# A change to a kernel

A Trainium2 kernel in raw Bass. Each change is traced through the code before it is run; then its result is given, and at the end why.

## The inputs

From the reference program:

~~~python
kernel_name = 'mk_seq_preln_d1_jaxref_r4_e9fa6a'
~~~

The reference program's inputs, by name, type and shape:

~~~text
L0_attn_x: float32 [2, 2048, 256]
L0_attn_Wq: float32 [256, 256]
L0_attn_bq: float32 [256]
L0_attn_Wk: float32 [256, 256]
L0_attn_bk: float32 [256]
L0_attn_Wv: float32 [256, 256]
L0_attn_bv: float32 [256]
L0_attn_Wo: float32 [256, 256]
L0_attn_bo: float32 [256]
L0_ffn_rW1: float32 [256, 512]
L0_ffn_rb1: float32 [512]
L0_ffn_rW2: float32 [512, 4]
L0_ffn_rb2: float32 [4]
L0_ffn_We1: float32 [4, 256, 1024]
L0_ffn_be1: float32 [4, 1024]
L0_ffn_We2: float32 [4, 1024, 256]
L0_ffn_be2: float32 [4, 256]
~~~

## The kernel

This version passes the check below. Parts that the changes do not touch are left out, as marked.

~~~python
from contextlib import ExitStack
import numpy as np
import concourse.bass as bass
from concourse import mybir
F32 = mybir.dt.float32
F32R = mybir.dt.float32r
BF16 = mybir.dt.bfloat16
ALU = mybir.AluOpType
ACT = mybir.ActivationFunctionType
AXIS = mybir.AxisListType
I32 = mybir.dt.int32
U32 = mybir.dt.uint32
P = 128
BATCH, SEQ, DIM = 2, 2048, 256
HEADS = 16
HD = DIM // HEADS
TOKENS = BATCH * SEQ
TILES = TOKENS // P
BT = 4
BLOCK = BT * P
BLOCKS = TOKENS // BLOCK
BPS = SEQ // BLOCK
ST = SEQ // P
KD = DIM // P
NHEADS = BATCH * HEADS
EXPERTS, HIDDEN, RHID = 4, 1024, 512
MH = HIDDEN // P
MR = RHID // P
JUMP, LOCAL_STRENGTH, WINDOW, EPS = 0.6, 0.4, 3, 1e-10
# ... lines 30 to 32 left out
STACK = HD * len(Q_ROWS)
SROWS = STACK + PIECES
ROW_TILES = 2
ROW_TILE = P // ROW_TILES
SPLIT = SEQ // ROW_TILES
STACK_ROWS = ROW_TILE + SROWS
STACK_DMAS = 2 * ROW_TILES * len(Q_ROWS)
WIN = P + 2 * WINDOW
BAND = BT * WIN + 2 * WINDOW
LOOK = 21
SHIFT_AT = 12
QUAD = 32
PER_TOKEN = 2
SLOTS = 512
ST_TILES = SLOTS // P
HALF_TILE = SLOTS // 2
REGION = TOKENS
XS_ROWS = EXPERTS * REGION + SLOTS
GATE_AT, ID_AT, ROW = DIM, DIM + EXPERTS, DIM + 8
CHUNK = 512
W_CHUNKS = 2 * DIM * HIDDEN // (P * CHUNK)
STEPS = TOKENS // HALF_TILE
HALF_TILES = PER_TOKEN * TOKENS // HALF_TILE + EXPERTS - 1
EARLY = PER_TOKEN * SEQ // SLOTS - EXPERTS + 1
SINGLES = EXPERTS + (HALF_TILES - EXPERTS) % 2
LATE = (HALF_TILES - SINGLES) // 2 - EARLY
PAIRS = EARLY + LATE
MOE_TILES = PAIRS + SINGLES
TILE_COL = list(range(EARLY))
for single in range(SINGLES):
    TILE_COL += range(EARLY + single * LATE // SINGLES, EARLY + (single + 1) * LATE // SINGLES)
    TILE_COL.append(PAIRS + single)
TILE_BT = [BT if col < PAIRS else BT // 2 for col in TILE_COL]
BT_UPTO = [sum(TILE_BT[:n]) for n in range(MOE_TILES + 1)]
def ds(start, size):
    return bass.ds(start, size)
def twice(engine, pairs, body):
    with engine.Fori(0, pairs - 1) as i:
        body(i, False)
    body(pairs - 1, True)
def wait_apart(engine, count, sem, value, held, held_value):
    if isinstance(value, int):
        engine.wait_ge(sem, value)
    else:
        engine.reg_mov(count, value)
        engine.wait_ge(held, held_value)
        engine.wait_ge(sem, count)
def load_stack(sp, dram, which, rows, stack, n, split, signal):
    for h in range(ROW_TILES):
        toks = slice(h * SPLIT, (h + 1) * SPLIT) if split else slice(0, SEQ)
        for j, c in enumerate(rows):
            row = h * ROW_TILE + j * HD
            sp.dma_start(stack[row:row + HD, :].bitcast(F32),
                         dram["qk_pieces"][which, ds(n, 1), :, c, toks].squeeze(0)).then_inc(signal, 16)
def load_max(sp, dram, q_stack, k_stack, n, signal):
    load_stack(sp, dram, 0, Q_ROWS, q_stack, n, False, signal)
    load_stack(sp, dram, 1, K_ROWS, k_stack, n, True, signal)
def load_score(sp, dram, q_stack, k_stack, n, signal):
    load_stack(sp, dram, 0, Q_ROWS, q_stack, n, True, signal)
    load_stack(sp, dram, 1, K_ROWS, k_stack, n, False, signal)
def mix_heads(nc, keep, out, i, m):
    b, kt = i // BPS, (i % BPS) * BT
    band, o, v = keep["band"], *(keep[n].rearrange("p b t h d -> p b t (h d)")[:, b, :, m * P:(m + 1) * P] for n in "ov")
    for t in range(BT):
        nc.tensor.matmul(out[:, t * P:(t + 1) * P], o[:, kt + t, :], keep["jump"][:], start=t == 0, stop=False)
    for t in range(BT):
        q0, q1 = max(0, t * P - WINDOW), min(BLOCK, (t + 1) * P + WINDOW)
# ... lines 100 to 109 stand in the diff
    def sem(name):
        return ctx.enter_context(nc.semaphore(name))
    x_sb, v_sb, ident, max_q, max_k = (keep[n] for n in ("x", "v", "ident", "max_q0", "max_k0"))
    w = {"q": sb("w_q", [P, KD, DIM]), "k": sb("w_k", [P, KD, DIM]), "v": keep["w_v"]}
    bias_v, xnT = keep["bias_v"], keep["xnT"]
    bias_qk = sb("bias_qk", [P, 2, KD])
    half = sb("half", [P, BT])
    stats = [sb(f"stats{u}", [P, BT, 6]) for u in range(2)]
    mv = [sb(f"mv{u}", [P, BT, 2]) for u in range(2)]
    var = [sb(f"var{u}", [P, BT]) for u in range(2)]
    rstd = [sb(f"rstd{u}", [P, BT]) for u in range(2)]
    xn = [sb(f"xn{u}", [P, BT, DIM]) for u in range(2)]
    pieces = [sb(f"pieces{u}", [P, 2, KD, PIECES, BLOCK], F32R) for u in range(2)]
    psum = keep["psum"]
    ps_t = psum[:, 0:2, :]
    ps_qk = [psum[:, 4 + j, :] for j in range(2 * KD)]
    QK = 2 * KD
    ident_in, weights_in, pool_set = sem("ident_in"), sem("weights_in"), sem("pool_set")
    biases_in = keep["biases_in"]
    x_in = [sem(f"x_in{u}") for u in range(2)]
    stats_done, mv_done, var_ready, rstd_ready = sem("stats_done"), sem("mv_done"), sem("var_ready"), sem("rstd_ready")
    xn_ready, t_ready, xnT_ready = sem("xn_ready"), sem("t_ready"), keep["xnT_ready"]
    qk_ready, piece_hi, piece_lo = sem("qk_ready"), sem("piece_hi"), keep["piece_lo"]
    stored, first_stack = keep["stored"], keep["first_stack"]
    pairs = BLOCKS // 2
    def peeled(engine, body):
        body(0, True, False)
        with engine.Fori(1, pairs - 1) as i:
            body(i, False, False)
        body(pairs - 1, False, True)
    @block.sync
    def _(sp):
        def load_x(n, u):
            sp.dma_start(x_sb[:, ds(n * BT, BT), :],
                         dram["x"].rearrange("(n p) f -> p n f", p=P)[:, ds(n * BT, BT), :]).then_inc(x_in[u], 16)
        def load_w(n, signal):
            sp.dma_start(w[n][:], dram[f"w{n}T"].rearrange("(k p) n -> p k n", p=P)).then_inc(signal, 16)
        load_x(0, 0)
        sp.dma_start(ident[:], dram["ident"]).then_inc(ident_in, 16)
        load_w("q", weights_in)
        load_x(1, 1)
        load_w("k", weights_in)
        for dst, src in ((bias_qk[:, 0, :], dram["bq"]), (bias_qk[:, 1, :], dram["bk"]),
                         (bias_v[:], dram["bv"].rearrange("(o f) -> o f", o=1).partition_broadcast(P)),
                         (keep["jump"][:], dram["jump"])):
            sp.dma_start(dst, src).then_inc(biases_in, 16)
        load_w("v", biases_in)
        with sp.Fori(1, pairs) as i:
            for u in range(2):
                sp.wait_ge(x_in[u], 16 * i)
                load_x(2 * i + u, u)
        for seq in range(BATCH):
            with sp.Fori(seq * BPS // 2, (seq + 1) * BPS // 2) as i:
                for u in range(2):
                    n = 2 * i + u
                    for qk in range(2):
                        for m in range(KD):
                            sp.wait_ge(piece_lo, QK * n + 2 * qk + m + 1)
                            head = seq * HEADS + m * (HEADS // KD)
                            dst = dram["qk_pieces"][qk, head:head + HEADS // KD, :, :, ds((n % BPS) * BLOCK, BLOCK)]
                            sp.dma_start(dst.rearrange("h d c t -> (h d) c t"),
                                         pieces[u][:, qk, m, :, :].bitcast(F32)).then_inc(stored[u], 16)
            for u in range(2):
                sp.wait_ge(stored[u], 16 * QK * (seq + 1) * BPS // 2)
            if seq == 0:
                load_max(sp, dram, max_q, max_k, 0, first_stack)
    @block.gpsimd
    def _(pool):
        nc.gpsimd.memset(half[:], -0.5).then_inc(pool_set, 1)
        nc.gpsimd.memset(v_sb[:, :, 0], 0.0).then_inc(pool_set, 1)
        nc.gpsimd.memset(v_sb[:, :, ST + 1], 0.0).then_inc(pool_set, 1)
# ... lines 181 to 281 left out
def attend(nc, ctx, dram, keep, block):
    def sb(name, shape, dt=F32):
        return ctx.enter_context(nc.sbuf_tensor(name, shape, dt))
    def sem(name):
        return ctx.enter_context(nc.semaphore(name))
    x_sb, v_sb, o_sb, ident = (keep[n] for n in ("x", "v", "o", "ident"))
# ... lines 288 to 292 left out
    w_v, bias_v, xnT = keep["w_v"], keep["bias_v"], keep["xnT"]
    w_r1 = sb("w_r1", [P, KD, RHID])
    bias_o = sb("bias_o", [P, DIM])
    v_ones = [sb(f"v_ones{u}", [P, ST, QUAD]) for u in range(2)]
    probs = [sb(f"probs{c}", [P, SEQ]) for c in range(2)]
    heads_sb = sb("heads_sb", [P, BLOCK])
    heads_tok = sb("heads_tok", [P, BLOCK])
    part_max, neg_max, shift, shift_row = (keep[n] for n in ("part_max", "neg_max", "shift", "shift_row"))
    inv_sum = sb("inv_sum", [P, ST])
    w_raw = sb("w_raw", [P, CHUNK])
    w_pair = sb("w_pair", [P, 2, CHUNK], F32R)
# ... lines 304 to 309 left out
    CH = BPS
    CHUNKS = (0, 2, 1, 3)
# ... lines 312 to 314 left out
    def unit(n, kb, c, ends=False):
        after = (kb > HEADS_AT + 1) + (kb > SHIFT_AT + 1 and not ends)
# ... lines 317 to 321 left out
    def count_of(at):
        return at[0] + at[1] + 1
    def bank_of(at):
        return ps_s[at[1] % RING]
    SHIFT_DMAS = PIECES * ROW_TILES
    PARTS = 2
# ... lines 328 to 334 left out
        keep[n] for n in ("biases_in", "xnT_ready", "piece_lo", "stored", "first_stack"))
# ... lines 336 to 338 left out
    v_in = sem("v_in")
# ... lines 340 to 348 left out
    pairs = NHEADS // 2
# ... lines 350 to 362 left out
    def v_tiles(b, vb):
        return v_sb[:, ds(b // BPS, 1), ds(1 + (b % BPS) * BT + 2 * vb, 2), :, :].squeeze(1)
    @block.sync
    def _(sp):
# ... lines 367 to 376 left out
        for dst, src in ((w_o[:], dram["woT"].rearrange("(k p) n -> p k n", p=P)),
                         (w_r1[:], dram["rW1"].rearrange("(k p) n -> p k n", p=P)),
                         (w_r2[:], dram["rW2"].rearrange("(k p) n -> p k n", p=P)),
                         (b_r1[:], dram["rb1"]),
                         (bias_o[:], dram["bo"].rearrange("(o f) -> o f", o=1).partition_broadcast(P))):
            sp.dma_start(dst, src).then_inc(route_in, 16)
        sp.wait_ge(first_copied, 1)
        load_shift(0)
        sp.dma_start(keep["band"][:], dram["band"][0]).then_inc(keep["band_in"], 16)
        def load_chunk(n):
            sp.dma_start(w_raw[:], dram["we"][ds(n, 1)].squeeze(0)).then_inc(w_in, 16)
        def store_chunk(n):
            sp.wait_ge(w_lo, n + 1)
            sp.dma_start(dram["w_split"][ds(n, 1)].squeeze(0), w_pair[:].bitcast(F32)).then_inc(w_stored, 16)
        def pad_slots(n):
            sp.dma_start(dram["xs"][ds(n * SLOTS, SLOTS), :], dram["pads"]).then_inc(pads_in, 16)
        pad_slots(NHEADS)
        sp.dma_start(dram["out"][TOKENS:, :], dram["pads"][:, 0:DIM]).then_inc(pads_in, 16)
        load_chunk(0)
        def body(i, last):
            for u in range(2):
                n = 2 * i + u
                if not last:
                    sp.wait_ge(m_ready, 2 * ST * (n + 1))
                    load_max(sp, dram, max_q[u], max_k[u], n + 2, max_in[u])
                pad_slots(n)
                store_chunk(n)
                if not (last and u):
                    load_chunk(n + 1)
                if not (last and u):
                    sp.wait_ge(exp_done, count_of(shift_unit(n)))
                    load_shift(1 - u)
                if not last:
                    sp.wait_ge(s_ready, count_of(unit(n, ST - 1, CH - 1)))
                    load_score(sp, dram, score_q[u], score_k[u], n + 2, score_in[u])
        twice(sp, pairs, body)
    @block.gpsimd
    def _(pool):
        for u in range(2):
            pool.wait_ge(stored[u], 16 * QK * BLOCKS // 2)
        pool.wait_ge(biases_in, 16 * 5)
        for u in range(2):
            for h in range(ROW_TILES):
                row = h * ROW_TILE
                nc.gpsimd.memset(score_k[u][row + QUAD:row + SROWS, :].bitcast(F32), 1.0).then_inc(ones_set, 1)
                pool.wait_ge(ones_set, ROW_TILES * u + h + 1)
        for u in range(2):
            nc.gpsimd.memset(v_ones[u][:], 1.0).then_inc(ones_set, 1)
            pool.wait_ge(ones_set, SCORE_ONES + u + 1)
        nc.gpsimd.memset(heads_sb[:], 1.0).then_inc(o_copied, 1)
        pool.wait_ge(o_copied, 1)
        def stage(n, u):
            nc.gpsimd.tensor_copy(v_ones[u][:, :, 0:HD], v_sb[:, n // HEADS, 1:ST + 1, n % HEADS, :]
                                  ).then_inc(v_in, 1)
        def add_bias(b):
            for vb in range(VB):
                pool.wait_ge(v_copied, VB * b + vb + 1)
                nc.gpsimd.tensor_tensor(v_tiles(b, vb), v_tiles(b, vb),
                                        bias_v[:].rearrange("p (o h d) -> p o h d", o=1, d=HD)
                                        .broadcast_to([P, 2, HEADS, HD]), ALU.add).then_inc(v_biased, 1)
        with pool.Fori(0, BPS) as b:
            add_bias(b)
        pool.wait_ge(v_biased, VB * BPS)
        stage(0, 0)
        pool.wait_ge(v_in, 1)
        stage(1, 1)
# ... lines 443 to 448 stand in the diff
        nc.gpsimd.tensor_tensor(w_r1_lo[:], w_r1[:], w_r1_hi[:].bitcast(F32), ALU.subtract).then_inc(route_split, 1)
        pool.wait_ge(route_split, 2)
        nc.gpsimd.tensor_tensor(x_sb[:], x_sb[:], bias_o[:].unsqueeze(1).broadcast_to([P, TILES, DIM]),
                                ALU.add).then_inc(route_split, 1)
        pool.wait_ge(route_split, 3)
        def split_shift(m):
            pool.wait_ge(shift_step, m + 1)
            if m == 1:
                pool.wait_ge(first_tr, 1)
            elif m > 1:
                pool.wait_ge(s_ready, count_of(shift_unit(m - 2)))
            nc.gpsimd.tensor_copy(shift[:, 0, :], neg_max[:]).then_inc(shift_hi, 1)
            pool.wait_ge(shift_hi, m + 1)
            nc.gpsimd.tensor_tensor(shift[:, 1, :], neg_max[:], shift[:, 0, :].bitcast(F32), ALU.subtract
                                    ).then_inc(shift_ready, 1)
        def normalise(n):
            tok = heads_tok[:].rearrange("p (c b e) -> p c b e", c=BT, b=BPS)
            inv = inv_sum[:].rearrange("p (c b) -> p c b", c=BT)
            pool.wait_ge(inv_ready, n + 1)
            out = o_sb[:, (n - 1) // HEADS, :, (n - 1) % HEADS, :] if n > 0 else keep["spare"]
            out = out.rearrange("p (b c) d -> p c b d", c=BT)
            nc.gpsimd.tensor_tensor(out, tok[:, :, :, 0:HD], inv.unsqueeze(3).broadcast_to([P, BT, BPS, HD]),
                                    ALU.mult).then_inc(tok_used, 1)
        def split_chunk(n):
            pool.wait_ge(w_in, 16 * (n + 1))
            pool.wait_ge(w_stored, 16 * (n + 1))
            nc.gpsimd.tensor_copy(w_pair[:, 0, :], w_raw[:]).then_inc(w_hi, 1)
            pool.wait_ge(w_hi, n + 1)
            nc.gpsimd.tensor_tensor(w_pair[:, 1, :], w_raw[:], w_pair[:, 0, :].bitcast(F32), ALU.subtract
                                    ).then_inc(w_lo, 1)
        pool.sem_inc(w_stored, 16)
        for n in range(NHEADS):
            split_chunk(n)
            normalise(n)
            if n + 1 < NHEADS:
                split_shift(n + 1)
            if n + 2 < NHEADS:
# ... lines 486 to 491 stand in the diff
        def maxima(g, t):
            for p in range(2):
                dve.wait_ge(m_ready, 2 * g + p + 1)
                nc.vector.tensor_reduce(part_max[:, t, p:p + 1], ps_m[p].rearrange("q b f -> q (b f)"),
                                        axis=AXIS.X, op=ALU.max).then_inc(m_read, 1)
        def split_shift(m):
            dve.wait_ge(m_read, 2 * ST * (m + 1))
            if not isinstance(m, int) or m > 0:
                dve.wait_ge(shift_ready, m)
            nc.vector.tensor_reduce(neg_max[:], part_max[:], axis=AXIS.X, op=ALU.max, negate=True
                                    ).then_inc(shift_step, 1)
            dve.wait_ge(shift_step, m + 1)
        def invert(n):
            tok = heads_tok[:].rearrange("p (c b e) -> p c b e", c=BT, b=BPS)
            inv = inv_sum[:].rearrange("p (c b) -> p c b", c=BT)
            dve.wait_ge(exp_done, count_of(heads_unit(n)))
            nc.vector.reciprocal(inv, tok[:, :, :, HD]).then_inc(inv_ready, 1)
        for t in range(ST):
            maxima(t, t)
        split_shift(0)
        dve.wait_ge(shift_step, 1)
        nc.vector.tensor_copy(shift[:, 0, :], neg_max[:]).then_inc(shift_hi, 1)
        dve.wait_ge(shift_hi, 1)
        nc.vector.tensor_tensor(shift[:, 1, :], neg_max[:], shift[:, 0, :].bitcast(F32), ALU.subtract
                                ).then_inc(shift_ready, 1)
        for t in range(LOOK - ST):
            maxima(ST + t, t)
        def body(i, last):
            for u in range(2):
                n = 2 * i + u
                for kb in range(ST):
                    ahead = kb + LOOK - ST
                    if not (last and u + ahead // ST > 0):
                        maxima(ST * (n + 1) + ahead, ahead % ST)
                    if kb == HEADS_AT + 1:
                        invert(n)
                    if ahead == ST - 1 and not (last and u):
                        split_shift(n + 1)
        twice(dve, pairs, body)
        dve.wait_ge(last_copied, 1)
        tok = heads_tok[:].rearrange("p (c b e) -> p c b e", c=BT, b=BPS)
        nc.vector.reciprocal(inv_sum[:].rearrange("p (c b) -> p c b", c=BT), tok[:, :, :, HD]).then_inc(inv_ready, 1)
    @block.scalar
    def _(act):
        act.sem_inc(pv_done, PV_OPEN)
        def exp(n, kb, c, ends):
            at, chunk = unit(n, kb, c, ends), CHUNKS[c]
            if c == 0:
                act.wait_ge(pv_done, ST * n + kb - 1 + PV_OPEN)
            act.wait_ge(s_ready, count_of(at))
            nc.scalar.activation(probs[kb % 2][:, chunk * BLOCK:(chunk + 1) * BLOCK], bank_of(at), ACT.Exp,
                                 scale=float(HD) ** -0.5).then_inc(exp_done, 1)
        def copy_shift(at):
            act.wait_ge(s_ready, count_of(at))
            nc.scalar.activation(shift_row[:], bank_of(at)[0:PIECES * ST, 0:P], ACT.Copy).then_inc(exp_done, 1)
        def copy_tok(n):
            if not isinstance(n, int) or n > 0:
                act.wait_ge(tok_used, n)
            act.wait_ge(s_ready, count_of(heads_unit(n)))
            nc.scalar.activation(heads_tok[:], bank_of(heads_unit(n)), ACT.Copy).then_inc(exp_done, 1)
        def copy_o(n):
            act.wait_ge(pv_done, ST * (n + 1) + PV_OPEN)
            nc.scalar.activation(heads_sb[:], ps_o, ACT.Copy).then_inc(o_copied, 1)
        def copy_v(b, vb, bank):
            act.wait_ge(v_ready, VB * b + vb + 1)
            nc.scalar.activation(v_tiles(b, vb), bank.rearrange("p (t h d) -> p t h d", t=2, d=HD), ACT.Copy
# ... lines 558 to 570 left out
        def body(i, last):
            for u in range(2):
                n = 2 * i + u
                ends = last and u == 1
                for kb in range(ST):
                    nxt = (n, kb + 1) if kb < ST - 1 else (n + 1, 0)
                    more = not (ends and kb == ST - 1)
                    for c in range(CH):
                        if more:
                            exp(*nxt, c, ends)
# ... lines 581 to 584 left out
                    if kb == SHIFT_AT and not ends:
# ... lines 586 to 589 left out
        act.wait_ge(tok_used, NHEADS)
        nc.scalar.activation(heads_tok[:], ps_tr, ACT.Copy).then_inc(last_copied, 1)
    @block.tensor
    def _(pe):
        count = pe.alloc_register("attend_count")
        def maxima(g, t, u, p):
            if not isinstance(g, int) or g > 0:
                pe.wait_ge(m_read, 2 * g + p - 1)
            for h in (1, 0):
                rows = slice(h * ROW_TILE, h * ROW_TILE + STACK)
                last = nc.tensor.matmul(ps_m[p][:, h, :], max_q[u][rows, t * P:(t + 1) * P],
                                        max_k[u][rows, p * BLOCK:(p + 1) * BLOCK], start=True, stop=True)
            last.then_inc(m_ready, 1)
        def wait_bank(at):
            if not isinstance(at[0], int) or at[0] + at[1] >= RING:
                pe.wait_ge(exp_done, at[0] + at[1] - RING + 1)
        def scores(n, kb, u, c, ends):
            at = unit(n, kb, c, ends)
            wait_bank(at)
            h, part = CHUNKS[c] // ROW_TILES, CHUNKS[c] % ROW_TILES
            rows = slice(h * ROW_TILE, h * ROW_TILE + SROWS)
            nc.tensor.matmul(bank_of(at), score_k[u][rows, kb * P:(kb + 1) * P],
                             score_q[u][rows, part * BLOCK:(part + 1) * BLOCK], start=True, stop=True
                             ).then_inc(s_ready, 1)
        def values(n, kb, u, part, ends):
            if part == 0:
                pe.wait_ge(exp_done, count_of(unit(n, kb, CH - 1, ends)))
                if kb == 0:
                    pe.wait_ge(o_copied, n + 1)
            at = part * BLOCK // PARTS
            for j in range(BPS):
                last = nc.tensor.matmul(ps_o[QUAD * j:QUAD * (j + 1), at:at + BLOCK // PARTS], v_ones[u][:, kb, :],
                                        probs[kb % 2][:, j * BLOCK + at:j * BLOCK + at + BLOCK // PARTS],
# ... lines 623 to 631 left out
        def project_v(r, t):
# ... lines 633 to 636 left out
            for k in range(KD):
                last = nc.tensor.matmul(ps_v[r][:, t * DIM:(t + 1) * DIM], xnT[:, b, k, toks], w_v[:, k, :],
                                        start=k == 0, stop=k == KD - 1)
            if t == 1:
                last.then_inc(v_ready, 1)
        pe.wait_ge(biases_in, 16 * 5)
        pe.wait_ge(xnT_ready, BLOCKS)
        for vt in range(V_AHEAD):
            project_v(vt // 2, vt % 2)
        pe.wait_ge(piece_lo, QK * BLOCKS)
        pe.wait_ge(first_stack, 16 * STACK_DMAS)
        for t in range(LOOK):
            if t == ST:
                pe.wait_ge(ones_set, POOL_SET)
                pe.wait_ge(max_in[1], 16 * STACK_DMAS)
            for p in range(2):
                half = 2 * t + p
                if half == SHIFT_HALF:
                    pe.wait_ge(shift_ready, 1)
                    transpose_shift(ps_shift).then_inc(first_tr, 1)
                maxima(t, t % ST, t // ST, p)
                if half == FIRST_SCORES:
                    pe.wait_ge(v_copied, BANKS - 1)
                    pe.wait_ge(score_in[0], 16 * STACK_DMAS)
                    pe.wait_ge(shift_in[0], 16 * SHIFT_DMAS)
                if half >= FIRST_SCORES:
                    scores(0, 0, 0, half - FIRST_SCORES, False)
                for vt in range(v_tiles_before(half), v_tiles_before(half + 1)):
                    project_v(vt // 2, vt % 2)
        pe.wait_ge(v_copied, BANKS)
        def body(i, last):
            for u in range(2):
                n = 2 * i + u
                ends = last and u == 1
                pe.wait_ge(v_in, n + 1)
                for kb in range(ST):
                    ahead = kb + LOOK - ST
                    g, mu = ST * (n + 1) + ahead, (u + 1 + ahead // ST) % 2
                    more_maxima = not (last and u + ahead // ST > 0)
                    more_scores = not (last and u == 1 and kb == ST - 1)
                    nxt = (n, kb + 1, u) if kb < ST - 1 else (n + 1, 0, 1 - u)
                    if ahead == ST and more_maxima:
                        pe.wait_ge(max_in[mu], 16 * STACK_DMAS * (i + 1 + u))
                    if kb == ST - 1 and more_scores:
                        pe.wait_ge(score_in[1 - u], 16 * STACK_DMAS * (i + 1 + u))
                        pe.wait_ge(shift_in[1 - u], 16 * SHIFT_DMAS * (i + 1 + u))
                    if more_scores:
                        scores(*nxt, 0, ends)
                    if more_maxima:
                        maxima(g, ahead % ST, mu, 0)
                    if more_scores:
                        scores(*nxt, 1, ends)
                    values(n, kb, u, 0, ends)
                    if more_scores:
                        scores(*nxt, 2, ends)
                    if more_maxima:
                        maxima(g, ahead % ST, mu, 1)
                    if more_scores:
                        scores(*nxt, 3, ends)
                    values(n, kb, u, 1, ends)
                    if kb == HEADS_AT:
                        wait_bank(heads_unit(n))
                        pe.wait_ge(o_copied, n + 1)
                        transpose_heads(bank_of(heads_unit(n))).then_inc(s_ready, 1)
                    if kb == SHIFT_AT and not ends:
                        wait_bank(shift_unit(n))
                        wait_apart(pe, count, shift_ready, n + 2, ones_set, POOL_SET)
                        transpose_shift(bank_of(shift_unit(n))[0:PIECES * ST, 0:P]).then_inc(s_ready, 1)
        twice(pe, pairs, body)
# ... lines 706 to 711 stand in the diff
        mix_heads(nc, keep, psum[:, 5, :], 0, 1).then_inc(keep["a_ready"][1], 1)
def route_and_experts(nc, ctx, dram, keep, block):
    def sb(name, shape, dt=F32):
        return ctx.enter_context(nc.sbuf_tensor(name, shape, dt))
    def sem(name):
        return ctx.enter_context(nc.semaphore(name))
    x_sb, v_sb, o_sb, ident, jump = (keep[n] for n in ("x", "v", "o", "ident", "jump"))
    w_o, w_r1_hi, w_r1_lo, w_r2, b_r1 = (keep[n] for n in ("w_o", "w_r1_hi", "w_r1_lo", "w_r2", "b_r1"))
    chosen, table = keep["chosen"], keep["table"]
    XROWS = 4
    band = keep["band"]
    half = sb("half_route", [P, BT])
    attnT = sb("attnT", [P, KD, BLOCK])
    stats = sb("stats_route", [P, BT, 6])
    mv = sb("mv_route", [P, BT, 2])
    var = sb("var_route", [P, BT])
    rstd = sb("rstd_route", [P, BT])
    xrow = [sb(f"xrow{u}", [P, BT, ROW]) for u in range(XROWS)]
    xT_hi, xT_lo = (sb(n, [P, KD, BLOCK], F32R) for n in ("route_xT_hi", "route_xT_lo"))
    rh = sb("rh", [P, MR, BLOCK])
    logitsT = sb("logitsT", [P, BLOCK])
    b_r2 = sb("b_r2", [P, EXPERTS])
    before = sb("before", [P, 2, EXPERTS, EXPERTS])
    numbers = sb("numbers", [P, 2 * EXPERTS + STEPS + 2 * PAIRS + SINGLES])
    ids = sb("ids", [P, TILES])
    counting = sb("counting", [P, 2, P])
    cuts = np.cumsum([0, EXPERTS, STEPS, PAIRS, EXPERTS, PAIRS, SINGLES])
    regions, half_steps, tile_at, expert_at, tile_slots, half_slots = (
        numbers[:, int(a):int(b)] for a, b in zip(cuts, cuts[1:]))
    odd_steps, even_steps = half_steps[:, 1::2], half_steps[:, 2::2]
    logits = sb("logits", [P, BT, EXPERTS])
    top = sb("top", [P, BT])
    below_top = sb("below_top", [P, BT, EXPERTS])
    prob = sb("prob", [P, BT, EXPERTS])
    beaten = sb("beaten", [P, BT, EXPERTS, EXPERTS])
    level = sb("level", [P, BT, EXPERTS, EXPERTS])
    rank = sb("rank", [P, BT, EXPERTS])
    mask = sb("mask", [P, BT, EXPERTS])
    pick = sb("pick", [P, PER_TOKEN, BT, EXPERTS])
    place = sb("place", [P, BT, EXPERTS])
    free_slot = sb("free_slot", [P, EXPERTS])
    picked = sb("picked", [P, PER_TOKEN, BT, EXPERTS])
    slot = sb("slot", [P, PER_TOKEN, BT])
    slot_at = [sb(f"slot_at{u}", [P, PER_TOKEN * BT], U32) for u in range(2)]
    count = sb("count", [P, EXPERTS])
    over = sb("over", [P, EXPERTS, STEPS])
    pairs_of = sb("pairs_of", [P, EXPERTS])
    halves_of = sb("halves_of", [P, EXPERTS])
    earlier = sb("earlier", [P, EXPERTS, EXPERTS])
    first_pair = sb("first_pair", [P, EXPERTS])
    first_half = sb("first_half", [P, EXPERTS])
    reached = sb("reached", [P, PAIRS, EXPERTS + 1])
    shift_of = sb("shift_of", [P, EXPERTS])
    by_expert = sb("by_expert", [P, PAIRS, EXPERTS])
    start_of = sb("start_of", [P, PAIRS])
    expert_of = sb("expert_of", [P, PAIRS])
    psum = keep["psum"]
    ps_a = [psum[:, 4, :], psum[:, 5, :]]
    ps_w = psum[:, 2:4, :]
    ps_t = psum[:, 0:2, :]
    ps_r = [psum[:, 6, :], psum[:, 7, :]]
    CELLS = BT * EXPERTS
    ps_place, ps_total = ps_a[0][:, 0:CELLS], ps_a[0][:, CELLS:CELLS + EXPERTS]
    half_set, consts_in = sem("half_set"), sem("route_consts_in")
    band_in, a_ready = keep["band_in"], keep["a_ready"]
    a_copied = [sem(f"a_copied{m}") for m in range(KD)]
# ... lines 778 to 795 left out
    ends = np.cumsum([0, BT * ROW, BT * ROW, SLOTS, SLOTS, MH + DIM, MH + DIM])
    xs0, xs1, h0, h1, biases0, biases1 = (x_at[:, int(a):int(b)] for a, b in zip(ends, ends[1:]))
    xs = [part.rearrange("p (t f) -> p t f", f=ROW) for part in (xs0, xs1)]
    h, biases = [h0, h1], [biases0, biases1]
    y = [x_sb[:, HALF * BT:HALF * BT + BT, :], attnT[:].rearrange("p k (a f) -> p (k a) f", f=DIM)]
    h_hi = [sb(f"h_hi{c}", [P, SLOTS], F32R)[:] for c in range(HALVES)]
    h_lo = [sb(f"h_lo{c}", [P, SLOTS], F32R)[:] for c in range(HALVES)]
    xT_hi0 = keep["w_end"][:, 0:KD * SLOTS].rearrange("p (k n) -> p k n", k=KD)
# ... lines 804 to 822 left out
        sem(n) for n in ("h_ready", "gelu_done", "h_hi_ready", "h_lo_ready", "h_used"))
    y_read, y_gated, out_stored = (sem(n) for n in ("y_read", "y_gated", "out_stored"))
    W1 = W_CHUNKS // 2
# ... lines 826 to 828 left out
    def _(sp):
        def all_partitions(name, pattern):
            return dram[name].rearrange(pattern, o=1).partition_broadcast(P)
        def load_band(i):
            sp.wait_ge(a_ready[KD - 1], i)
            sp.dma_start(band[:], dram["band"][i % BPS]).then_inc(band_in, 16)
# ... lines 835 to 847 left out
        def load_tile(i):
# ... lines 849 to 872 left out
            sp.dma_start(w[u][:, 0:W1].bitcast(F32),
                         dram["w_split"][ds(expert * W_CHUNKS, W1)].rearrange("c p s f -> p c s f")
# ... lines 875 to 882 left out
            sp.dma_start(w[u][:, W1:].bitcast(F32),
                         dram["w_split"][ds(expert * W_CHUNKS + W1, W_CHUNKS - W1)].rearrange("c p s f -> p c s f")
# ... lines 885 to 894 left out
    def _(pool):
# ... lines 896 to 902 left out
        def scatter(i):
            if i == 0:
                pool.wait_ge(keep["pads_in"], 16 * (NHEADS + 2))
            pool.wait_ge(slot_ready, i + 1)
            for c in range(PER_TOKEN):
                for t in range(BT):
                    at = slot_at[i % 2][:, c * BT + t:c * BT + t + 1]
                    nc.gpsimd.indirect_dma_start(dram["xs"], bass.IndirectOffsetOnAxis(ap=at, axis=0),
# ... lines 911 to 918 left out
        def store_rows(i):
# ... lines 920 to 928 left out
            for t in range(TILE_BT[i]):
                nc.gpsimd.indirect_dma_start(dram["out"],
                                             bass.IndirectOffsetOnAxis(ap=token[i % TOKEN_SETS][:, t:t + 1], axis=0),
# ... lines 932 to 996 left out
    def _(dve):
# ... lines 998 to 1104 left out
        def normalise(i):
# ... lines 1106 to 1127 left out
            for t in range(BT):
                last = nc.vector.tensor_scalar(row[:, t, 0:DIM], x_sb[:, i * BT + t, :],
# ... lines 1130 to 1157 left out
        def add_bias(i):
# ... lines 1159 to 1164 left out
            nc.vector.tensor_tensor(y[u][:, 0:bt, :], ps_y[u].rearrange("p b (t f) -> p (b t) f", f=DIM)[:, 0:bt, :],
                                    biases[u][:, MH:].unsqueeze(1).broadcast_to([P, bt, DIM]), ALU.add
                                    ).then_inc(y_read, 1)
        def weigh_rows(i):
# ... lines 1169 to 1171 left out
            nc.vector.tensor_tensor(y[u][:, 0:bt, :], y[u][:, 0:bt, :],
                                    gate[u][:, 0:bt].unsqueeze(2).broadcast_to([P, bt, DIM]), ALU.mult
# ... lines 1174 to 1219 left out
    def _(pe):
# ... lines 1221 to 1227 left out
        def projection(i):
# ... lines 1229 to 1232 left out
            for t in range(BT):
                for k in range(KD):
                    last = nc.tensor.matmul(ps_w[:, t // 2, (t % 2) * DIM:(t % 2 + 1) * DIM],
# ... lines 1236 to 1300 left out
        def hidden(i, m):
# ... lines 1302 to 1308 left out
            at, n = (m % 4) * P, TILE_BT[i] * P
            terms = [(c, xx, k) for c, xx in ((0, hi), (0, lo), (1, hi)) for k in range(KD)]
            for j, (c, xx, k) in enumerate(terms):
                last = nc.tensor.matmul(ps_h[m % PS_H][:, 0:n], w[u][:, 2 * k + m // 4, c, at:at + P], xx[:, k, 0:n],
                                        start=j == 0, stop=j == len(terms) - 1)
            last.then_inc(h_ready, 1)
        def output(i, m):
# ... lines 1316 to 1323 left out
                    pe.wait_ge(y_read, i - 1)
            pe.wait_ge(h_lo_ready, s + 1)
            chunk, at = W1 + m // 2, (m % 2) * DIM
            for t in range(TILE_BT[i]):
                toks = slice(t * P, (t + 1) * P)
                for j, (hs, c) in enumerate(((h_hi, 0), (h_hi, 1), (h_lo, 0))):
                    last = nc.tensor.matmul(ps_y[u][:, t // 2, (t % 2) * DIM:(t % 2 + 1) * DIM],
                                            hs[m % HALVES][:, toks], w[u][:, chunk, c, at:at + DIM],
                                            start=m == 0 and j == 0 and t % 2 == 0,
                                            stop=m == MH - 1 and j == 2 and t % 2 == 1)
            last.then_inc(h_used, 1)
        projection(0)
        heads(1)
        for i in range(BLOCKS):
            transposes(i)
            if i >= 1:
                router_logits(i - 1)
            if i >= 2:
                count_slots(i - 2)
            if i + 1 < BLOCKS:
                projection(i + 1)
            if i >= 1:
                transpose_logits(i - 1)
            if i + 2 < BLOCKS:
                heads(i + 2)
            if i == BLOCKS - 1:
                tile_transposes(0)
            router(i)
        count_slots(BLOCKS - 2)
        hidden(0, 0)
        router_logits(BLOCKS - 1)
        hidden(0, 1)
        transpose_logits(BLOCKS - 1)
        for i in range(MOE_TILES):
            for m in range(MH):
                if m == TURN and i + 1 < MOE_TILES:
                    tile_transposes(i + 1)
                if m + LAG < MH:
                    hidden(i, m + LAG)
                elif i + 1 < MOE_TILES:
                    hidden(i + 1, m + LAG - MH)
                output(i, m)
                if i == 0 and m == LAST_GATES:
                    count_slots(BLOCKS - 1)
def program(nc, dram):
    with ExitStack() as whole:
        def sb(name, shape, dt=F32):
            return whole.enter_context(nc.sbuf_tensor(name, shape, dt))
        def sem(name):
            return whole.enter_context(nc.semaphore(name))
        keep = {
            "x": sb("x_sb", [P, TILES, DIM]), "ident": sb("ident_sb", [P, P]), "jump": sb("jump_sb", [P, P]),
            "chosen": sb("chosen", [P, MOE_TILES, EXPERTS]), "table": sb("table", [P, 2, MOE_TILES], I32),
            "w_stored": sem("w_stored"), "pads_in": sem("pads_in"),
            "psum": whole.enter_context(nc.psum_tensor("psum", [P, 8, BLOCK], F32)),
        }
        dram["qk_pieces"] = nc.dram_tensor("qk_pieces", (2, NHEADS, HD, PIECES, SEQ), F32, kind="Internal").ap()
        dram["w_split"] = nc.dram_tensor("w_split", (EXPERTS * W_CHUNKS, P, 2, CHUNK), F32, kind="Internal").ap()
        dram["xs"] = nc.dram_tensor("xs", (XS_ROWS, ROW), F32, kind="Internal").ap()
        with ExitStack() as tokens:
            def token_sb(name, shape, dt=F32):
                return tokens.enter_context(nc.sbuf_tensor(name, shape, dt))
            keep["band"] = token_sb("band", [P, BAND])
            keep["band_in"], keep["a_ready"] = sem("band_in"), [sem(f"a_ready{m}") for m in range(KD)]
            keep["w_o"] = token_sb("w_o", [P, KD, DIM])
            for n in ("w_r1_hi", "w_r1_lo"):
# ... lines 1390 to 1405 stand in the diff
                    keep[n] = head_sb(n, shape, dt)
                for n in ("biases_in", "xnT_ready", "piece_lo", "first_stack"):
                    keep[n] = sem(n)
                keep["stored"] = [sem(f"stored{u}") for u in range(2)]
                with nc.Block() as block:
                    for stage in (project, attend):
# ... lines 1412 to 1418 stand in the diff
    q, t = np.arange(SEQ)[:, None], np.arange(SEQ)[None, :]
    d = (q - t).astype(np.float32)
    k = np.where(np.abs(d) <= WINDOW, np.exp(-d ** 2 / np.float32(2.0 * LOCAL_STRENGTH ** 2)), np.float32(0))
    k = k / (k.sum(-1, keepdims=True, dtype=np.float32) + np.float32(EPS))
    k = (np.float32(1.0 - JUMP) * k).astype(np.float32)
    padded = np.zeros((SEQ + 2 * P, SEQ + 2 * P), np.float32)
    padded[P:-P, P:-P] = k
    band = np.zeros((BPS, P, BAND), np.float32)
    for j in range(BPS):
        start = P + j * BLOCK
        for t in range(BT):
            key = start + t * P
            band[j, :, t * WIN:(t + 1) * WIN] = padded[key - WINDOW:key + P + WINDOW, key:key + P].T
        halo = band[j, :, BT * WIN:]
        halo[96:, 0:WINDOW] = padded[start:start + WINDOW, start - P:start].T[96:]
        end = start + BLOCK
        halo[:96, WINDOW:] = padded[end - WINDOW:end, end:end + P].T[:96]
    return band
def kernel(**inputs):
    import concourse.bacc as bacc
    from concourse.bass_utils import run_bass_kernel_spmd
    a = {n.split("_", 2)[2]: np.asarray(v) for n, v in inputs.items() if n.startswith("L0_attn_")}
    f = {n.split("_", 2)[2]: np.asarray(v) for n, v in inputs.items() if n.startswith("L0_ffn_")}
    eye = np.eye(P, dtype=np.float32)
    j, e = np.arange(EXPERTS)[None, :], np.arange(EXPERTS)[:, None]
    pads = np.zeros((SLOTS, ROW), np.float32)
    pads[:, ID_AT] = TOKENS + np.arange(SLOTS)
    we1 = f["We1"].reshape(EXPERTS, KD, P, HIDDEN // CHUNK, CHUNK).transpose(0, 1, 3, 2, 4)
    we2 = f["We2"].reshape(EXPERTS, MH * DIM // CHUNK, CHUNK // DIM, P, DIM).transpose(0, 1, 3, 2, 4)
    we = np.concatenate([we1.reshape(EXPERTS, -1, P, CHUNK), we2.reshape(EXPERTS, -1, P, CHUNK)], axis=1)
    be = np.zeros((EXPERTS, P, MH + DIM), np.float32)
    be[:, :, :MH] = f["be1"].reshape(EXPERTS, MH, P).transpose(0, 2, 1)
    be[:, :, MH:] = f["be2"][:, None, :]
    numbers = np.concatenate([REGION * np.arange(EXPERTS), HALF_TILE * np.arange(STEPS),
                              np.arange(PAIRS), np.arange(EXPERTS), SLOTS * np.arange(PAIRS),
                              HALF_TILE * np.arange(SINGLES)])
    p, t = np.arange(P)[:, None], np.arange(P)[None, :]
    w_r2 = np.zeros((RHID, QUAD), np.float32)
    w_r2[:, :EXPERTS] = f["rW2"]
    def columns(v):
        return v.reshape(-1, P).T
    arrays = {
        "x": a["x"].reshape(TOKENS, DIM),
        "wqT": a["Wq"].T, "wkT": a["Wk"].T, "wvT": a["Wv"].T, "woT": a["Wo"].T,
        "bq": columns(a["bq"]), "bk": columns(a["bk"]), "bv": a["bv"], "bo": a["bo"],
        "rW1": f["rW1"], "rb1": columns(f["rb1"]), "rW2": w_r2, "rb2": f["rb2"],
        "we": we.reshape(-1, P, CHUNK), "be": be, "pads": pads, "numbers": numbers.astype(np.float32),
        "ids": (np.arange(TILES)[None, :] * P + p).astype(np.float32),
        "counting": np.stack([p < t, p < P + t], axis=1).astype(np.float32),
        "ident": eye, "jump": np.float32(JUMP) * eye, "band": local_band(),
        "before": np.stack([j > e, j < e]).astype(np.float32),
    }
    nc = bacc.Bacc("TRN2", target_bir_lowering=False, num_devices=1)
    arrays = {n: np.ascontiguousarray(v) for n, v in arrays.items()}
    dram = {n: nc.dram_tensor(f"in_{n}", v.shape, mybir.dt.from_np(v.dtype), kind="ExternalInput").ap()
            for n, v in arrays.items()}
    dram["out"] = nc.dram_tensor("out", (TOKENS + SLOTS, DIM), F32, kind="ExternalOutput").ap()
    program(nc, dram)
    r = run_bass_kernel_spmd(nc, [{f"in_{n}": v for n, v in arrays.items()}], core_ids=[0])
    return r.results[0]["out"][:TOKENS].reshape(BATCH, SEQ, DIM)
~~~

## The check

Each version is built for the chip and then run in the instruction-level simulator with its race detector on. The run must end, and the outputs must be finite and agree with the reference within bounds. A version can fail by a data race, a semaphore race, a deadlock, NaN or inf, wrong values, a read of memory that it has not written, or a refusal by the build. The simulator fills memory that was never written with NaN and refuses most reads of bytes that still belong to an earlier tile. The race detector takes semaphore waits and drains, with what follows from them, as order. Queue order serves between TensorE's matmuls and transposes, except in the row-tile case below; on another engine it does not order a compute instruction's write after an earlier compute instruction's read, whatever the distance. It also counts as data races, when nothing orders them, two engines on one PSUM bank and 32-partition quadrant, reads included; two matmuls from different row tiles of one tiling mode into one bank and quadrant; and two Pool instructions in which different Q7 cores both read or both write the same 16 partitions, the cores being counted from each operand's start partition. A wait on an engine's compute instruction covers its earlier compute instructions. Most reads of SBUF or PSUM bytes last written under another tensor's name are refused, padding included.

## Change 1, to the kernel above

~~~diff
--- before.py
+++ after.py
@@ -100,10 +100,9 @@
         c0 = t * WIN + q0 - (t * P - WINDOW)
         nc.tensor.matmul(out[:, q0:q1], v[:, kt + 1 + t, :], band[:, c0:c0 + q1 - q0],
                          start=False, stop=False)
-    for at, q0, c0 in ((kt, 0, BT * WIN), (kt + BT + 1, BLOCK - WINDOW, BT * WIN + WINDOW)):
-        last = nc.tensor.matmul(out[:, q0:q0 + WINDOW], v[:, at, :], band[:, c0:c0 + WINDOW],
-                                start=False, stop=q0 > 0)
-    return last
+    ends = bass.AP(out.tensor, out.offset, [out.ap[0], [BLOCK - WINDOW, 2], [1, WINDOW]])
+    return nc.tensor.matmul(ends, keep["edge"][i][:, m * P:(m + 1) * P],
+                            band[:, BT * WIN:].rearrange("p (e w) -> p e w", e=2), start=False, stop=True)
 def project(nc, ctx, dram, keep, block):
     def sb(name, shape, dt=F32):
         return ctx.enter_context(nc.sbuf_tensor(name, shape, dt))
@@ -443,6 +442,12 @@
         with pool.Fori(BPS, BLOCKS) as b:
             add_bias(b)
         pool.wait_ge(v_biased, VB * BLOCKS)
+        def edge(b):
+            kt, rows = (b % BPS) * BT, keep["edge"][b].rearrange("p (h d) -> p h d", d=HD)
+            nc.gpsimd.tensor_copy(rows[96:], v_sb[96:, b // BPS, kt]).then_inc(keep["edge_made"], 1)
+            pool.wait_ge(keep["edge_made"], 2 * b + 1)
+            nc.gpsimd.tensor_copy(rows[:96], v_sb[:96, b // BPS, kt + BT + 1]).then_inc(keep["edge_made"], 1)
+            pool.wait_ge(keep["edge_made"], 2 * b + 2)
         pool.wait_ge(route_in, 16 * 5)
         nc.gpsimd.tensor_copy(w_r1_hi[:], w_r1[:]).then_inc(route_split, 1)
         pool.wait_ge(route_split, 1)
@@ -486,6 +491,9 @@
                 pool.wait_ge(pv_done, ST * (n + 1) + PV_OPEN)
                 pool.wait_ge(v_in, n + 2)
                 stage(n + 2, n % 2)
+            if n < BLOCKS:
+                pool.wait_ge(v_in, n + 3)
+                edge(n)
         normalise(NHEADS)
     @block.vector
     def _(dve):
@@ -706,6 +714,7 @@
         pe.wait_ge(keep["band_in"], 16)
         pe.wait_ge(m_read, 2 * ST * NHEADS)
         pe.wait_ge(tok_used, HEADS)
+        pe.wait_ge(keep["edge_made"], 2 * BLOCKS)
         mix_heads(nc, keep, psum[:, 4, :], 0, 0).then_inc(keep["a_ready"][0], 1)
         pe.wait_ge(o_copied, NHEADS + 1)
         transpose_heads(ps_tr).then_inc(last_tr, 1)
@@ -1390,16 +1399,20 @@
                 keep[n] = token_sb(n, [P, KD, RHID], F32R)
             keep["w_r2"] = token_sb("w_r2", [P, MR, QUAD])
             keep["b_r1"] = token_sb("b_r1", [P, MR])
+            keep["edge_made"] = sem("edge_made")
             with ExitStack() as heads:
                 def head_sb(name, shape, dt=F32):
                     return heads.enter_context(nc.sbuf_tensor(name, shape, dt))
                 keep["v"] = head_sb("v_sb", [P, BATCH, ST + 2, HEADS, HD])[:]
                 keep["o"] = head_sb("o_sb", [P, BATCH, ST, HEADS, HD])[:]
+                keep["w_v"] = head_sb("w_v", [P, KD, DIM])
+                keep["bias_v"] = head_sb("bias_v", [P, DIM])
+                edge = head_sb("edge", [P, BLOCKS - KD - 1, DIM])
+                keep["edge"] = ([keep["w_v"][:, k, :] for k in range(KD)] + [keep["bias_v"][:]]
+                                + [edge[:, b, :] for b in range(BLOCKS - KD - 1)])
                 keep["spare"] = head_sb("spare", [P, ST, HD])[:]
                 for n, toks in (("max_q0", SEQ), ("max_k0", SPLIT)):
                     keep[n] = head_sb(n, [STACK_ROWS, toks], F32R)
-                keep["w_v"] = head_sb("w_v", [P, KD, DIM])
-                keep["bias_v"] = head_sb("bias_v", [P, DIM])
                 keep["xnT"] = keep["o"].rearrange("p s (b k t) h d -> p (s b) k (t h d)", b=BPS, k=KD)
                 for n, shape, dt in (("part_max", [P, ST, 2], F32), ("neg_max", [P, ST], F32),
                                      ("shift", [P, PIECES, ST], F32R), ("shift_row", [PIECES * ST, P], F32R)):
@@ -1412,7 +1425,7 @@
                         with ExitStack() as ctx:
                             stage(nc, ctx, dram, keep, block)
             keep["w"] = [token_sb(f"w{u}", [P, W_CHUNKS, 2, CHUNK], F32R) for u in range(2)]
-            keep["w_end"] = token_sb("w_end", [P, NHEADS * (ST + 2) * HD + (NHEADS + 1) * ST * HD - 4 * W_CHUNKS * CHUNK], F32R)
+            keep["w_end"] = token_sb("w_end", [P, NHEADS * (ST + 2) * HD + (NHEADS + 1) * ST * HD + BLOCKS * DIM - 4 * W_CHUNKS * CHUNK], F32R)
             with nc.Block() as block, ExitStack() as ctx:
                 route_and_experts(nc, ctx, dram, keep, block)
 def local_band():
~~~

### Trace

1. Hunks in order.
 - `mix_heads`: two halo matmuls into `out` columns 0:3 and 509:512 become one, with stationary `keep["edge"][i]`, six moving columns and a hand-built output AP (banks 4 and 5).
 - `attend` Pool: new `edge(b)`, two copies from `v_sb`, semaphore `edge_made`.
 - Pool head loop: `edge(n)` for n < 8, after a wait on `v_in`.
 - PE tail: a wait for `edge_made` at 16.
 - `program`: `edge_made`; `w_v` and `bias_v` moved ahead of `spare`; new `edge` [128, 5, 256]; list `keep["edge"]` over w_v (2 entries), bias_v (1) and edge (5).
 - `w_end` grows by `BLOCKS * DIM` = 2048 floats.

2. Arithmetic of the merged matmul. Moving operand `band[:, BT * WIN:]` is 6 columns viewed as [2, 3]. `local_band` fills `halo[96:, 0:WINDOW]` and `halo[:96, WINDOW:]`; `band` starts as `np.zeros`, so the rest is 0. Columns 0:3 therefore see only rows 96..127 of the stationary, and columns 3:6 only rows 0..95. `edge(b)` puts tile `kt` in rows 96.. and tile `kt + BT + 1` in rows ..95, the same tiles the removed loop used. For b = 0: tiles 0 and 5; b = 3: 12 and 17; b = 7: sequence 1, 12 and 17. Index 17 is the last of ST + 2 = 18. The rows use (h d) order, and `m * P` slices them as `v` was sliced. Values agree.

3. Is the output AP legal? `[out.ap[0], [BLOCK - WINDOW, 2], [1, WINDOW]]` has partition dim 0, then step 509 count 2, then 3 elements: columns 0..2 and 509..511, inside one 2 KiB bank, and offset 0 past `out.offset`. Constructor fields follow tensor, offset, ap. Both matmul operands are fp32 SBUF. The Trainium skill's PSUM page says a strided output sets bits only on the columns it addresses; those columns were already written by the `jump` matmuls, whose t = 0 has `start` and whose four slices cover 0..511. With `start=False` the new matmul adds. `stop=True` is on the last matmul, and its return value takes `.then_inc`. `i` is a Python int at the printed calls of `mix_heads`.

4. Who writes `edge` before it is read? Pool, in the unrolled `for n in range(NHEADS)`, n = 0..7, two increments each: 16 in all. PE waits `2 * BLOCKS` = 16 before `mix_heads(..., 0, 0)`. The second mix follows on PE. Later ones run after a new Block. All eight entries are full width: 128 partitions by 256. First read is after first write.

5. Overwriting w_v: does PE still read it? `project_v` reads `w_v[:, k, :]`, and `v_ready` rises on its t = 1 call. ACT `copy_v` waits `v_ready`, Pool `add_bias` waits `v_copied` up to VB * BLOCKS, and Pool waits `v_biased, VB * BLOCKS` before the definition of `edge`. The chain reaches the last projection, so the write is ordered. `bias_v` is read only by Pool's `add_bias` among printed lines; the same wait completes those. The loads into w_v and bias_v are behind Pool's `biases_in, 16 * 5`.

6. Source bytes. Tiles 1..16 of `v_sb` were last written by `add_bias`, waited. Tiles 0 and 17 come from Pool memsets in `project`; a wait on a later Pool instruction (`v_biased`) covers them. So b = 0 and b = 3 read ordered zeros.

7. Q7 cores: `rows[96:]` starts at partition 96, so counted from the operand start, core 0 serves 96..111 where full-height Pool instructions use core 6. Is each neighbour separated? Before it: `pool.wait_ge(v_in, n + 3)`. Stage 0 gives 1, stage 1 gives 2, and `stage(n + 2)` gives n + 3. At n = 0 it is stage 2 and value 3; n = 3, value 6; n = 7, stage 9 and value 10. `n + 2 < NHEADS` holds, so that stage is issued immediately before, and waiting on it covers all earlier Pool work. Between the copies: `edge_made` ≥ 2b + 1. After: 2b + 2, so 1, 2 at b = 0 and 15, 16 at b = 7. The following `split_chunk` cannot overlap. Every pair is ordered by a wait. Start partitions 96 (32 rows) and 0 (96 rows) leave input and output in the same quadrant, all SBUF.

8. Deadlock? The new waits in the loop are on Pool's own just-issued instructions. PE's wait for 16 comes after its whole head loop, while Pool finishes edge(7) at head 7 of 32. No circular need. `edge_made` is incremented by Pool alone in one order, with each increment waited before the next, so no ambiguous meeting.

9. Overlay in the last stage. v is 32·18·16 = 9216 floats, o 8192, ending at 17408. Then w_v 512, bias_v 256, edge 1280 end at 19456, and spare 256 ends at 19712. `w0` and `w1` take 16384 (8 chunks · 2 · 512 each). `w_end` = 9216 + 8448 + 2048 − 16384 = 3328, ending at 19712. Coverage is exact, so no route tensor is allocated over live edges. `xT_hi0` is `w_end[:, 0:1024]`, bytes of floats 16384..17408, stopping exactly where edge starts. Any other use of `w_end` would be in left-out lines. Printed writes do not touch edge.

10. Names: edges 0..2 are written and read as w_v and bias_v, 3..7 as edge. `max_q0` and the later tensors shift addresses only. `xnT` is still a view of `o`, whose place did not move.

11. Space in `attend`, floats per partition. Whole: 8192 + 128 + 128 + 80 + 40 = 8568. Token tensors: 542 + 512 + 2048 + 128 + 4 = 3234. Heads: 19712, then 2048 + 1024, then, with two pieces (the hi and lo halves that `split_shift` writes), 32 + 16 + 32 + 128 = 208. Sum 34794. The second max pair and two score pairs, whose allocations are left out, have sizes that follow from the loads: 9216. Printed attend tensors: 1024 + 256 + 1024 + 4096 + 512 + 512 + 16 + 512 + 1024 = 8976. Total 52986 floats = 211944 B. The Trainium skill's SBUF page gives about 208 KiB usable on trn2: about 900 B are left. Small alignment padding (band at 2168 B, b_r1 at 16 B) costs tens of bytes. It fits, provided the left-out lines 304 to 309 allocate nothing sizeable in SBUF.

12. Space in the last stage: 11802 + 19712 before its own tensors, whose printed ones come to roughly 13500 floats. About 45000 of 53248, so the extra 8 KiB has room unless left-out lines are large. `project` is well below `attend`.

13. Weighing. No fault is established. The riskiest new access is the partition-96 Pool copy into bytes that were w_v. It is closed for the cores by `pool.wait_ge(v_in, n + 3)` and the `edge_made` waits, and for PE by `v_biased` at VB * BLOCKS. The remaining doubt is the roughly 1 KiB space margin and unseen uses of `w_end`. The forecast is a pass.

Verdict before the run: it passes the check (chance of passing: 83 in 100).

### Result

The version passed the check. It also gave the right result on a Trainium2 chip.

## Why change 1 passed

A near version failed with a data race:

~~~text
RaceCondition: Single-core race (core 0)
READ(w_v) without proper synchronization with prior op WRITE(xrow2) which is Pool instruction #256, but this READ is only synchronized with Pool instructions through #252.
Prior Instruction I-6517 :  PL Memset out=[dt.float32@xrow2_set+260:[[1056, 128], [264, 4], [1, 4]]] mode=Const constant=0  update:S[half_set]++1
Current Instruction I-9498 :  PE Matmult out=[dt.float32@psum_set+2048:[[4096, 128], [509, 2], [1, 3]]] in=[dt.float32@band_set+536:[[542, 128], [1, 6]], dt.float32@w_v_set+256:[[512, 128], [1, 128]]] start_tensor_calc=False stop_tensor_calc=True tile_size=(128, 128) tile_position=(0, 0)  update:S[a_ready0]++1
~~~

From that version to this one:

~~~diff
--- before.py
+++ after.py
@@ -1406,7 +1406,4 @@
                 keep["v"] = head_sb("v_sb", [P, BATCH, ST + 2, HEADS, HD])[:]
                 keep["o"] = head_sb("o_sb", [P, BATCH, ST, HEADS, HD])[:]
-                keep["spare"] = head_sb("spare", [P, ST, HD])[:]
-                for n, toks in (("max_q0", SEQ), ("max_k0", SPLIT)):
-                    keep[n] = head_sb(n, [STACK_ROWS, toks], F32R)
                 keep["w_v"] = head_sb("w_v", [P, KD, DIM])
                 keep["bias_v"] = head_sb("bias_v", [P, DIM])
@@ -1414,4 +1411,7 @@
                 keep["edge"] = ([keep["w_v"][:, k, :] for k in range(KD)] + [keep["bias_v"][:]]
                                 + [edge[:, b, :] for b in range(BLOCKS - KD - 1)])
+                keep["spare"] = head_sb("spare", [P, ST, HD])[:]
+                for n, toks in (("max_q0", SEQ), ("max_k0", SPLIT)):
+                    keep[n] = head_sb(n, [STACK_ROWS, toks], F32R)
                 keep["xnT"] = keep["o"].rearrange("p s (b k t) h d -> p (s b) k (t h d)", b=BPS, k=KD)
                 for n, shape, dt in (("part_max", [P, ST, 2], F32), ("neg_max", [P, ST], F32),
@@ -1426,5 +1426,5 @@
                             stage(nc, ctx, dram, keep, block)
             keep["w"] = [token_sb(f"w{u}", [P, W_CHUNKS, 2, CHUNK], F32R) for u in range(2)]
-            keep["w_end"] = token_sb("w_end", [P, NHEADS * (ST + 2) * HD + (NHEADS + 1) * ST * HD - 4 * W_CHUNKS * CHUNK], F32R)
+            keep["w_end"] = token_sb("w_end", [P, NHEADS * (ST + 2) * HD + (NHEADS + 1) * ST * HD + BLOCKS * DIM - 4 * W_CHUNKS * CHUNK], F32R)
             with nc.Block() as block, ExitStack() as ctx:
                 route_and_experts(nc, ctx, dram, keep, block)
~~~

`keep["edge"]` is written in `attend`, but its last readers, `mix_heads` for later blocks, run in `route_and_experts`, after the `heads` stack has closed. Bytes freed there go to the next allocations in order, so only `w` and `w_end`, allocated first, can hold other tensors off them.

In floats per partition the passing order is v 9216, o 8192, w_v 512, bias_v 256, edge 1280, spare 256: the edges fill 17408 to 19456. `w` takes 16384 and `w_end`, with the added `BLOCKS * DIM` = 2048, takes 3328, ending at 19712. No route tensor lands on the edges, and the printed slice `keep["w_end"][:, 0:KD * SLOTS]` stops at 17408.

The near version kept w_v behind spare, max_q0 and max_k0, from 20736, while its `w_end` ended at 17664. `xrow2` was placed over w_v there, and its Pool memset I-6517 was unordered with PE matmul I-9498, which reads `w_v_set+256`, that is `edge[1]`, for `a_ready0`. The three hunks move the edges below the end of `w_end` and lengthen it. The rule comes from the message: an access to bytes another tensor now writes needs synchronisation. The reservation comes from the code.

The Pool copies starting at partition 96 are separated from their neighbours by the waits on `v_in` and `edge_made`.

The trace in hindsight. The forecast was right. Step 9 decided it: v, o, w_v, bias_v, edge and spare sum to 19712, exactly where `w_end` ends, so no route tensor overlies the edges. Step 7 closes the Pool neighbours.

Step 12 is false in "roughly 13500 floats": the printed tensors come to 14968, counting `HALVES` as 4, so the total is about 46500. The conclusion stands.

Step 11's 52986 floats recounts correctly, but rests on left-out lines and on two pieces. The result settles that the kernel fits and that unseen uses of `w_end` do not disturb the edges in the runs made, on simulator and chip.

To carry over. When a change makes a buffer outlive the stack that allocated it, add up the offsets of the next stage's allocations and check that a reserved, otherwise unwritten range covers every live byte until its last read.
